# A change to a kernel

A Trainium2 kernel in raw Bass. Each change is traced through the code before it is run; then its result is given, and at the end why.

## The inputs

From the reference program:

~~~python
kernel_name = 'mk_metaformer_d2_conv_nchw1024_r4_f7f9a3'
~~~

The reference program's inputs, by name, type and shape:

~~~text
x: float32 [32, 256, 14, 14]
L0_conv_c1_centroids: float32 [64, 16, 4]
L0_conv_c1_lut: float32 [64, 16, 64]
L0_conv_c1_invt: float32 []
L0_conv_c2_centroids: float32 [64, 16, 9]
L0_conv_c2_lut: float32 [64, 16, 64]
L0_conv_c2_invt: float32 []
L0_conv_c3_centroids: float32 [16, 16, 4]
L0_conv_c3_lut: float32 [16, 16, 256]
L0_conv_c3_invt: float32 []
L0_conv_bn1_g: float32 [64]
L0_conv_bn1_b: float32 [64]
L0_conv_bn2_g: float32 [64]
L0_conv_bn2_b: float32 [64]
L0_conv_bn3_g: float32 [256]
L0_conv_bn3_b: float32 [256]
L0_ffn_router_w: float32 [32, 256]
L0_ffn_expert_weights: float32 [32, 256, 256]
L1_conv_W1: float32 [8, 16, 256]
L1_conv_b1: float32 [8, 16]
L1_conv_W2: float32 [8, 256, 16]
L1_conv_b2: float32 [8, 256]
L1_conv_Wg: float32 [8, 256]
L1_conv_bg: float32 [8]
L1_ffn_Wm: float32 [256, 256]
L1_ffn_bm: float32 [256]
L1_ffn_expert_emb: float32 [32, 16]
L1_ffn_W1: float32 [16, 32, 128]
L1_ffn_b1: float32 [16, 128]
L1_ffn_W2: float32 [16, 128, 32]
L1_ffn_b2: float32 [16, 32]
L1_ffn_Wo: float32 [256, 256]
L1_ffn_bo: float32 [256]
~~~

## The kernel

This version passes the check below. Parts that the changes do not touch are left out, as marked.

~~~python
from contextlib import ExitStack
import concourse.bass as bass
from concourse import mybir
F32 = mybir.dt.float32
F32R = mybir.dt.float32r
U32 = mybir.dt.uint32
ALU = mybir.AluOpType
ACT = mybir.ActivationFunctionType
AX = mybir.AxisListType
B, C, HH = 32, 256, 14
HW = HH * HH
IMGS = 2
CH = IMGS * HW
T = B // IMGS
SUB = 98
NSUB = CH // SUB
# ... lines 17 to 21 left out
NH, NE, HD, HID = 8, 16, 32, 128
NEG = -3.0e38
EPS_LN_C, EPS_LN_T = 1e-6, 1e-5
def wait(eng, sem, value):
    if not (isinstance(value, int) and value <= 0):
        eng.wait_ge(sem, value)
def staged(eng, front, back, count=T, slots=1, late=None):
# ... lines 29 to 46 left out
def build(nc, x, c1T, c2T, c3T, invts, lut1, lut2, lut3, bn1, bn2, bn3, routerT, w_moe,
          se_w1T, se_b1, se_w2T, se_b2, se_wgT, se_bg, wm, bm, emb, w1, b1, w2, b2, wo, bo, out):
    with ExitStack() as ctx:
        def sb(name, shape, dt=F32):
            return ctx.enter_context(nc.sbuf_tensor(name, shape, dt))
        def sem(name):
            return nc.alloc_semaphore(name=name)
# ... lines 54 to 122 left out
        s_zero, s_zf = sem("s_zero"), sem("s_zf")
# ... lines 124 to 126 left out
        s_const = sem("s_const")
        s_go = sem("s_go")
# ... lines 129 to 141 left out
        s_set = sem("s_set")
        s_iota = sem("s_iota")
        s_inv, s_cen = sem("s_inv"), [sem(f"s_cen{i}") for i in range(3)]
        s_lut = [sem(f"s_lut{i}") for i in range(3)]
# ... lines 146 to 245 left out
        class Centroids:
            def __init__(self, sb2, name, which, KP, blocks, per, groups, mask, bank):
# ... lines 248 to 258 left out
                self.small, self.w, self.cs, self.hi, self.ind = (sem(f"{name}_{x}") for x in ("small", "w", "cs", "hi", "ind"))
# ... lines 260 to 284 left out
            def indices(self, eng):
                ps = self.ps.rearrange("p (g c) -> p g c", g=self.groups)
                eng.wait_ge(self.cs, 1)
                eng.tensor_copy(self.c_hi, ps).then_inc(self.hi, 1)
                eng.wait_ge(self.hi, 1)
                eng.tensor_tensor(self.c_lo, ps, self.c_hi.bitcast(F32), ALU.subtract).then_inc(self.hi, 1)
                eng.scalar_tensor_tensor(out=self.c_tm, in0=self.c_hi.bitcast(F32), scalar=row16[:, 0:1],
                                         in1=b_sel[:, 0:self.groups], op0=ALU.mult, op1=ALU.add).then_inc(self.hi, 1)
                eng.wait_ge(self.hi, 3)
                eng.scalar_tensor_tensor(out=self.ind_w[:], in0=self.c_lo, scalar=row17[:, 0:1],
                                         in1=self.c_tm, op0=ALU.mult, op1=ALU.add).then_inc(self.ind, 1)
        class Norm:
            def __init__(self, name, eps, bank=None):
                self.eps = eps
                self.bank = psM[:] if bank is None else bank
                self.mean, self.dev, self.sqr, self.var, self.log, self.rstd, self.done = (
                    sem(f"{name}_{x}") for x in ("mean", "dev", "sqr", "var", "log", "rstd", "done"))
# ... lines 302 to 326 left out
        def bn_coefs(name, halves, P, gb):
            s = sem(f"{name}_bn")
# ... lines 329 to 353 left out
        def amm8(name, first, KP, which, lut_s, blocks, mask, Y, SR):
            per = 64 // blocks
            with phase() as c2:
# ... lines 357 to 378 left out
                S = {x: sem(f"{name}_{x}") for x in (
                    "wr", "one", "full", "frow", "xsum", "mean", "dev", "sqr", "sqs", "var", "ln", "rstd", "nrm", "vr", "nsc", "max",
                    "tr", "nmt", "sc", "exp", "z", "lz", "rec", "bc", "mul", "look", "lut", "out", "st")}
                ld = [sem(f"{name}_ld{u}") for u in range(3)]
# ... lines 383 to 691 left out
        def bn_pairs(name, gb):
            s = sem(f"{name}_bn")
# ... lines 694 to 724 left out
        s_pad0, s_pad, s_padst = sem("s_pad0"), sem("s_pad"), [sem(f"s_padst{q}") for q in range(PQ)]
# ... lines 726 to 748 left out
        with phase() as c2:
# ... lines 750 to 762 left out
            S = {x: sem(f"c_{x}") for x in (
# ... lines 764 to 837 left out
                                mm = eng.matmul(ps4[:, i, 0:HALF], b_sel[p:p + 32, 0], rzb[p:p + 32], start=True, stop=True)
                            mm.then_inc(S["bc"], 1)
                        if live(f):
                            wait(eng, S["max"], (f + 1) * NSUB)
                            for sub in range(NSUB):
                                mm = eng.transpose(psN[:, 0, sub * SUB:(sub + 1) * SUB], nm[:, sub], ident[0:SUB, 0:SUB])
                            mm.then_inc(S["tr"], 1)
                        if live(m):
                            wait(eng, S["exp"], m + 1)
                            wait(eng, S["max"], min(m + 2, T) * NSUB)
                            for i in range(4):
                                p = 32 * (2 * (i % 2) + i // 2)
                                mm = eng.matmul(psN[p:p + 32, 1, 0:HALF], z_sel[:, 2], exs[:, m % 2, i], start=True, stop=True,
                                                tile_position=(0, p))
                            mm.then_inc(S["z"], 1)
                @block.vector
                def _(eng):
                    def negmax(f, b):
                        wait(eng, S["nsc"], f * 2 + b + 1)
                        if b == 0:
                            wait(eng, S["tr"], f)
                        for h in range(2):
                            eng.tensor_reduce(nm[:, 2 * b + h, 64 * b:64 * b + 64].rearrange("p (j x) -> p j x", j=2)[:, :, 0:8],
                                              psN[0:SUB, b, h * 256:(h + 1) * 256].rearrange("p (j c k) -> p j c k", j=2, k=KC), AX.X,
                                              ALU.max, negate=True).then_inc(S["max"], 1)
                    def statistics(t):
                        wait(eng, S["out"], t + 1)
                        for o in range(2):
                            eng.bn_stats(stats[:, o, t], OUT[:, o, t])
                    K.scale(eng)
                    K.spread(eng)
                    eng.wait_ge(K.w, 2)
                    eng.tensor_copy(wb_r[:], wb.rearrange("p a k -> p (a k)")).then_inc(S["wr"], 1)
                    eng.tensor_copy(cb_r[:], cb.rearrange("p a k -> p (a k)")).then_inc(S["wr"], 1)
                    eng.wait_ge(S["one"], 2)
                    for s in range(T + 5):
                        f, l = s - 1, s - 3
                        if live(f):
                            negmax(f, 0)
                            negmax(f, 1)
                        if f == 0:
                            K.indices(eng)
                        if live(l):
                            wait(eng, S["bc"], l + 1)
                            wait(eng, S["lut"], l)
                            eng.tensor_tensor(at4[:], exs[:, l % 2], ps4[:, :, 0:HALF], ALU.mult).then_inc(S["mul"], 1)
                        if live(l - 2):
                            statistics(l - 2)
                @block.scalar
                def _(eng):
                    for s in range(T + 4):
                        n, f, m, l = s, s - 1, s - 2, s - 3
                        if live(m):
                            wait(eng, S["sc"], m + 1)
                            wait(eng, S["mul"], m - 1)
                            eng.activation(exs[:, m % 2], ps4[:, :, 0:HALF], ACT.Exp).then_inc(S["exp"], 1)
                        if live(n):
                            wait(eng, S["sc"], n - 2)
                            wait(eng, S["yr"], n - 2)
                            eng.activation(y[:, n % 3], YB[:, n], ACT.Relu, bias=bnb[:, 0:1], scale=bns[:, 0:1]).then_inc(S["y"], 1)
                        if live(l - 1):
                            wait(eng, S["lut"], l)
                            eng.activation(OUT[:, :, l - 1], psMO[:, :, 0:CH], ACT.Copy).then_inc(S["out"], 1)
                        if live(f):
                            wait(eng, S["tr"], f + 1)
                            eng.activation(nmT[:], psN[:, 0, 0:CH], ACT.Copy).then_inc(S["nmt"], 1)
                        if live(m):
                            wait(eng, S["z"], m + 1)
                            eng.activation(rzb[:], psN[:, 1, 0:HALF], ACT.Ln).then_inc(S["lz"], 1)
                            wait(eng, S["lz"], m + 1)
                            eng.activation(rzb[:], rzb[:], ACT.Exp, scale=-1.0).then_inc(S["rec"], 1)
# ... lines 909 to 915 stand in the diff
        q_wb = [sem(f"q_wb{a}") for a in range(3)]
        q_st = [sem(f"q_st{a}") for a in range(2)]
        w1_r = sb("w1_r", [128, NE, HID], F32R)
        b1_s = sb("b1_s", [HID, NE])
        b2_s = sb("b2_s", [128, 4])
        bo_s = sb("bo_s", [128, 2])
        foldm = sb("fold", [128, HD])
        rs16 = sb("rs16", [SUB, 6, NSUB * NH])
        rev16 = sb("rev16", [SUB, NE])
        rev_i = sb("rev_i", [SUB, NE], U32)
        wts = sb("wts", [128, CH])
        d_ctx = phase()
        def sbd(name, shape, dt=F32):
            return d_ctx.enter_context(nc.sbuf_tensor(name, shape, dt))
        w_moe_s = BIG
        SLOT = sbd("SLOT", [SUB, NT, 2], U32)
        P12 = sbd("P12", [SUB, NT, 2])
        EID = sbd("EID", [1, TILES], U32)
        GC = 2
        NGR = T // GC
        GS = GC * NSUB
        XB = 5
        r_ctx = ExitStack()
        def sbr(name, shape, dt=F32):
            return r_ctx.enter_context(nc.sbuf_tensor(name, shape, dt))
        router_s = sbr("router_s", [128, 2, E0])
        before = sbr("before", [SUB, SUB])
        before_r = sbr("before_r", [SUB, SUB], F32R)
        iota_i = sbr("iota_i", [SUB, E0 + TILES + 1], U32)
        rev = sbr("rev", [SUB, E0])
        tiles_f = sbr("tiles_f", [E0, TILES])
        expert_f = sbr("expert_f", [E0, 1])
        xnb = sbr("xnb", [SUB, XB, NSUB, C])
        dl = sbr("dl", [SUB, GS, E0])
        exa = sbr("exa", [SUB, GS, E0])
        am = sbr("am", [SUB, GS, E0])
        sc2 = sbr("sc2", [SUB, GS, E0])
        MK = sbr("MK", [SUB, 2, GS, E0])
        MS = sbr("MS", [SUB, GS, E0], F32R)
        MM = sbr("MM", [SUB, 2, GS, E0])
        mx = sbr("mx", [SUB, 6, GS])
        sl = sbr("sl", [SUB, 2, GS])
        rows_s = sbr("rows_s", [SUB, 2, E0])
        st = sbr("st", [E0, 2, 3])
        col = sbr("col", [E0, 8])
        vec = sbr("vec", [E0, 3])
        rhs_n = sbr("rhs_n", [E0, E0])
        rhs_v = sbr("rhs_v", [E0, 3, E0])
        owned = sbr("owned", [E0, TILES])
        pre = [at[:], rz[:]]
        psL, psP = psN[:, 0], psN[:, 1]
        tot_ps, nb_ps, rows_ps = psP[0:E0, 480:481], psP[0:E0, 481:482], psP[0:SUB, 288:288 + 2 * E0]
        D = {k: sem(f"d_{k}") for k in ("w", "set", "const", "pre", "relu", "x1", "mean", "dev", "sqr", "var", "log", "rstd", "nrm",
                                        "tr", "lgd", "ev", "dl", "exp", "top", "e2", "mask", "tot", "rank", "rhsn", "nb", "rhsv", "rows",
                                        "rowv", "slot", "own", "eid", "chain", "wm")}
        d_ld = [sem(f"d_ld{u}") for u in range(2)]
        d_sc = [sem(f"d_sc{b}") for b in range(XB)]
        def freed_by(e):
            last = 0
            for h in range(2):
                lo, hi = max(512 * e, T * CH * h), min(512 * e + 512, T * CH * (h + 1))
                if lo < hi:
                    last = max(last, (hi - 1 - T * CH * h) // CH + 1)
            return last
        def of_chunk(t):
            return V[:, :, t]
        with nc.Block() as block:
            @block.sync
            def _(eng):
                eng.dma_start(router_s[:], routerT.rearrange("(h p) e -> p h e", p=128)).then_inc(D["w"], 16)
                todo = sorted(range(E0), key=lambda e: (freed_by(e), e))
                def weights(chunks):
                    while todo and freed_by(todo[0]) <= chunks:
# ... lines 989 to 1000 left out
            def _(eng):
                eng.memset(before[:], 1.0).then_inc(D["set"], 1)
# ... lines 1003 to 1006 left out
                eng.memset(owned[:], 0.0).then_inc(D["set"], 1)
                eng.wait_ge(D["set"], 2)
                eng.affine_select(out=before[:], in_=before[:], compare_op=ALU.is_ge, fill=0.0, base=-1,
                                  pattern=[[1, SUB]], channel_multiplier=-1).then_inc(D["set"], 1)
# ... lines 1011 to 1013 left out
                eng.wait_ge(D["set"], 3)
# ... lines 1015 to 1272 left out
        X = {k: sem(f"x_{k}") for k in ("tr", "ev", "mm", "y")}
        x_ld = [sem(f"x_ld{u}") for u in range(2)]
        x_st = [sem(f"x_st{u}") for u in range(2)]
# ... lines 1276 to 1329 left out
        RT2 = 16
        EARLY = 2
# ... lines 1332 to 1338 left out
        def route_tile(r, i):
            if r < EARLY:
                return early_tile(2 + r % 2) if i == EXP else early[i]
            return rt[:, i + r % 2 if i == EXP else i]
        GATE_STORES = []
        for r in range(T):
            cuts = [r * CH] + [c for c in range(0, NTOK, UT) if r * CH < c < (r + 1) * CH] + [(r + 1) * CH]
            GATE_STORES.append([(a // UT, a % UT, a - r * CH, b - a) for a, b in zip(cuts, cuts[1:])])
        def stored_gates(r):
            return 16 * sum(len(s) for s in GATE_STORES[:r])
        def gates_ps(use):
            return ps4[:, 3, 64:64 + CH] if use < EARLY else psY[use % 2]
        def route(eng, r, steps):
# ... lines 1352 to 1355 left out
            for i in steps:
                if i == 0:
                    wait(eng, q_ex[r % 2], (r // 2 + 1) * 16)
                wait(eng, Q["rt"], r * RT2 + i)
# ... lines 1360 to 1366 left out
                    m = eng.tensor_tensor(L(EQ), L(EQ), revb, ALU.mult)
                if i in (4, 11):
                    m = eng.tensor_reduce(S_(2 if i == 4 else 3), L(EQ), AX.X, ALU.max)
                if i in (5, 12):
                    m = eng.tensor_tensor(L(M1 if i == 5 else M2), L(EQ), many(2 if i == 5 else 3), ALU.is_equal)
                if i == 6:
                    m = eng.reciprocal(S_(5), S_(4))
                if i == 7:
                    m = eng.scalar_tensor_tensor(out=L(L2), in0=L(M1), scalar=NEG, in1=L(EXP), op0=ALU.mult, op1=ALU.add)
                if i == 8:
                    m = eng.tensor_reduce(S_(1), L(L2), AX.X, ALU.max)
                if i == 13:
                    m = eng.tensor_tensor(L(M2), L(M1), L(M2), ALU.add)
                if i == 14:
                    m = eng.tensor_tensor(L(M2), L(EXP), L(M2), ALU.mult)
                if i == 15:
                    m = eng.tensor_tensor(L(M1), L(M2), many(5), ALU.mult)
                m.then_inc(Q["rt"], 1)
        def route_load(eng, r):
            wait(eng, Q["rt"], (r - 1) * RT2)
            eng.dma_start(route_tile(r, EXP).rearrange("p s e -> p (s e)"), ex_d.ap()[r]).then_inc(q_ex[r % 2], 16)
        def route_pe(eng, r, use):
            wait(eng, Q["rt"], (r + 1) * RT2)
            wait(eng, Q["got"], use if r < EARLY else use - 1)
            for s in range(NSUB):
                m = eng.transpose(gates_ps(use)[:, s * SUB:(s + 1) * SUB],
                                  route_tile(r, M1)[:, s * NH:(s + 1) * NH].rearrange("p h e -> p (h e)"), ident[0:SUB, 0:SUB])
            m.then_inc(Q["put"], 1)
        def route_copy(eng, r, use):
            wait(eng, Q["put"], use + 1)
            wait(eng, q_wst, stored_gates(r))
            eng.tensor_copy(wts[:], gates_ps(use)[:, 0:CH]).then_inc(Q["got"], 1)
        def route_store(eng, r, use):
            wait(eng, Q["got"], use + 1)
            for c, at_, off, n in GATE_STORES[r]:
                eng.dma_start(wt_d.ap()[c].rearrange("h e n -> (h e) n")[:, at_:at_ + n], wts[:, off:off + n]).then_inc(q_wst, 16)
        H = {k: sem(f"h_{k}") for k in ("w", "set", "scl", "w0", "y", "tr", "x2", "mean1", "dev1", "sq1", "var1", "log1", "rstd1", "n1",
                                        "ys", "gate", "max", "gexp", "hid", "div", "gtr", "gt", "bc", "mul", "w2", "sgx", "sig", "x3",
                                        "mean2", "dev2", "sq2", "var2", "log2", "rstd2", "n2", "lin", "hs", "hi", "lo", "lgd", "mx", "dl", "exp")}
        GB = 3
        h_g = [sem(f"h_g{b}") for b in range(GB)]
        f_hst = sem("f_hst")
        f_wst = [sem(f"f_wst{u}") for u in range(2)]
        hs_d = nc.dram_tensor("hs_d", [2, C, T * CH], F32)
        wt_d = nc.dram_tensor("wt_d", [-(-(T * CH) // 256), NH, NE, 256], F32)
        ex_d = nc.dram_tensor("ex_d", [T, SUB, NSUB * NH * NE], F32)
        HE = NH * NE
        SE_E = 8
        SC = sbd("SC", [128, T, 2, IMGS])
        gath = sbd("gath", [SUB, GB, NSUB * 2, C])
        yn = sbd("yn", [SUB, 2, NSUB, C])
        w1t = sbd("w1t", [128, 2, 128])
        wgt = sbd("wgt", [128, 2, SE_E])
        w2t = sbd("w2t", [128, C])
        b1t = sbd("b1t", [128, 1])
        b2t = sbd("b2t", [SE_E, C])
        bgt = sbd("bgt", [1, SE_E])
        gate = sbd("gate", [IMGS, 2, SE_E])
        gs = sbd("gs", [IMGS, 3])
        gT = sbd("gT", [SE_E, IMGS])
        hid = sbd("hid", [128, IMGS])
        sg = sbd("sg", [128, 2, IMGS])
        wm_s = sbd("wm_s", [128, 2, C])
        bm_s = sbd("bm_s", [128, 2])
        embd = sbd("embd", [128, 4, NE])
        dlf = sbd("dlf", [SUB, NSUB * NH, NE])
        exf = sbd("exf", [SUB, 2, NSUB * NH, NE])
        mxf = sbd("mxf", [SUB, NSUB * NH])
        hs = BIG[:, 2 * T * CH:2 * T * CH + 4 * CH].rearrange("p (u h c) -> p u h c", u=2, h=2)
        hs_r = xs.bitcast(F32R)
        sq2, rs2 = ex, at[:, 0]
# ... lines 1438 to 1445 stand in the diff
            return row.unsqueeze(1).to_broadcast([128, 2, CH])
        with nc.Block() as block:
            @block.sync
            def _(eng):
                for dst, src in ((w1t[:], se_w1T.rearrange("(h p) e -> p h e", p=128)), (wgt[:], se_wgT.rearrange("(h p) e -> p h e", p=128)),
                                 (w2t[:], se_w2T), (b1t[:], se_b1), (b2t[:], se_b2), (bgt[:], se_bg),
                                 (wm_s[:], wm.rearrange("(h p) e -> p h e", p=128)), (bm_s[:], bm)):
                    eng.dma_start(dst, src).then_inc(H["w"], 16)
                eng.wait_ge(H["set"], 1)
                for q in range(4):
                    eng.dma_start(embd[32 * q:32 * q + 32, q], emb).then_inc(H["w"], 16)
                for q in range(4):
                    eng.dma_start(w1_s[32 * q:32 * q + 32], w1).then_inc(Q["w"], 16)
                eng.dma_start(b1_s[:], b1).then_inc(Q["w"], 16)
                eng.dma_start(b2_s[:], b2).then_inc(Q["w"], 16)
                eng.dma_start(bo_s[:], bo).then_inc(Q["w"], 16)
                for c in range(T):
                    wait(eng, H["lo"], c + 1)
                    for i in range(2):
                        eng.dma_start(hs_d.ap()[i].rearrange("(h p) (t c) -> t p h c", h=2, t=T)[c], hs_r[:, i].bitcast(F32)).then_inc(f_hst, 16)
                    wait(eng, H["exp"], c + 1)
                    eng.dma_start(ex_d.ap()[c], exf[:, c % 2].rearrange("p s e -> p (s e)")).then_inc(f_wst[c % 2], 16)
                    if 2 <= c < 2 + EARLY:
# ... lines 1469 to 1481 stand in the diff
                eng.iota(rev_i[:], pattern=[[-1, NE]], base=NE, channel_multiplier=0).then_inc(Q["set"], 1)
                eng.wait_ge(Q["set"], 1)
                eng.tensor_copy(rev16[:], rev_i[:]).then_inc(Q["set"], 1)
                eng.memset(foldm[:], 0.0).then_inc(Q["set"], 1)
                for r in range(4):
                    eng.wait_ge(Q["set"], r + 3)
                    eng.affine_select(out=foldm[:], in_=foldm[:], compare_op=ALU.not_equal, fill=1.0,
                                      base=-32 * r, pattern=[[-1, HD]], channel_multiplier=1).then_inc(Q["set"], 1)
                def gather(c):
                    wait(eng, H["w0"], c - GB + 1)
                    wait(eng, H["y"], 2 * (c - GB + 1))
                    for s in range(NSUB):
                        for j in range(2):
                            eng.indirect_dma_start(gath[:, c % GB, 2 * s + j], None, yg_d.ap(),
                                                   bass.IndirectOffsetOnAxis(ap=SLOT[:, c * NSUB + s, j:j + 1], axis=0)).then_inc(h_g[c % GB], 16)
                def split(c):
                    wait(eng, H["hs"], c + 1)
                    wait(eng, f_hst, c * 32)
                    eng.tensor_copy(hs_r[:, 0], hs[:, c % 2]).then_inc(H["hi"], 1)
                    wait(eng, H["hi"], c + 1)
                    eng.tensor_tensor(hs_r[:, 1], hs[:, c % 2], hs_r[:, 0].bitcast(F32), ALU.subtract).then_inc(H["lo"], 1)
                LEAD = 8
                for c in range(T + LEAD):
                    if live(c):
                        gather(c)
                    if live(c - LEAD):
                        split(c - LEAD)
            @block.vector
            def _(eng):
                def weigh_second(c):
                    wait(eng, h_g[c % GB], (c // GB + 1) * 16 * NSUB * 2)
                    wait(eng, H["w0"], c + 1)
                    for s in range(NSUB):
                        m = eng.scalar_tensor_tensor(out=yn[:, c % 2, s], in0=gath[:, c % GB, 2 * s + 1],
                                                     scalar=P12[:, c * NSUB + s, 1:2], in1=yn[:, c % 2, s],
                                                     op0=ALU.mult, op1=ALU.add)
                        if s % 2 == 1:
                            m.then_inc(H["y"], 1)
                def add_experts(c):
                    wait(eng, H["tr"], c + 1)
                    eng.tensor_tensor(V[:, :, c], V[:, :, c], psN[:, :, 0:CH], ALU.add).then_inc(H["x2"], 1)
                def deviation_1(c):
                    wait(eng, H["mean1"], c + 1)
                    eng.tensor_tensor(OUT[:, :, c], V[:, :, c], both(psM[:, 0:CH]), ALU.subtract).then_inc(H["dev1"], 1)
                def normalise_1(c):
                    wait(eng, H["rstd1"], c + 1)
                    eng.tensor_tensor(OUT[:, :, c], OUT[:, :, c], both(rs[:]), ALU.mult).then_inc(H["n1"], 1)
                    wait(eng, H["n1"], c + 1)
                    eng.tensor_reduce(YS[:, c], OUT[:, :, c].rearrange("p h (b w) -> p h b w", b=IMGS), AX.X, ALU.add).then_inc(H["ys"], 1)
                def gate_max(c):
                    wait(eng, H["gate"], c + 1)
                    eng.tensor_reduce(gs[:, 0:1], gate_ps, AX.X, ALU.max, negate=True).then_inc(H["max"], 1)
                def gate_share(c):
                    wait(eng, H["gexp"], c + 1)
                    eng.reciprocal(gs[:, 2:3], gs[:, 1:2]).then_inc(H["div"], 1)
                    wait(eng, H["div"], 2 * c + 1)
                    eng.tensor_scalar(gate[:, 1], gate[:, 0], gs[:, 2:3], None, ALU.mult).then_inc(H["div"], 1)
                def gate_hidden(c):
                    wait(eng, H["bc"], c + 1)
                    wait(eng, H["hid"], c + 1)
                    eng.tensor_tensor(hid[:], hid[:], bc_ps, ALU.mult).then_inc(H["mul"], 1)
                def excite(c):
                    wait(eng, H["sgx"], c + 1)
                    eng.tensor_scalar(sg[:], sg[:], 1.0, None, ALU.add).then_inc(H["sig"], 1)
                    wait(eng, H["sig"], 2 * c + 1)
                    eng.reciprocal(SC[:, c], sg[:]).then_inc(H["sig"], 1)
                    wait(eng, H["sig"], 2 * c + 2)
                    for h in range(2):
                        for b in range(IMGS):
                            w_ = slice(b * HW, (b + 1) * HW)
# ... lines 1552 to 1572 left out
                for s in range(1, T + 7):
# ... lines 1574 to 1595 left out
                    if s == 3:
                        eng.wait_ge(Q["w"], 7 * 16)
                        eng.tensor_copy(w1_r[:], w1_s[:]).then_inc(Q["hi"], 1)
                    if s in (4, 5):
                        eng.wait_ge(Q["hi"], 1)
                        rows = slice(32 if s == 4 else 96, 64 if s == 4 else 128)
                        eng.tensor_tensor(w1_r[rows], w1_s[rows], w1_r[rows].bitcast(F32), ALU.subtract).then_inc(Q["hi"], 1)
                        eng.wait_ge(Q["set"], 2)
                    if s in EARLY_STEPS:
                        r, steps = EARLY_STEPS[s]
                        route(eng, r, steps)
                        if steps[-1] == RT2 - 1:
                            route_copy(eng, r, r)
            @block.scalar
            def _(eng):
# ... lines 1611 to 1650 left out
                def sigmoid_exp(c):
                    wait(eng, H["w2"], c + 1)
# ... lines 1653 to 1681 left out
            def _(eng):
# ... lines 1683 to 1729 left out
                def gate_out(c):
# ... lines 1731 to 1735 left out
                    m.then_inc(H["w2"], 1)
                def linear(c):
                    wait(eng, H["n2"], c + 1)
                    wait(eng, H["hs"], c)
                    for m_ in range(2):
                        for h in range(2):
                            m = eng.matmul(ps4[:, m_, 0:CH], wm_s[:, h, m_ * 128:(m_ + 1) * 128], vv[:, c % 2, h],
                                           start=(h == 0), stop=(h == 1))
                    m.then_inc(H["lin"], 1)
                def logits(c):
                    wait(eng, H["hs"], c + 1)
                    wait(eng, H["dl"], c)
                    for s in range(NSUB):
                        for m_ in range(2):
                            dst = psL[:, s * HE + m_ * 64:s * HE + m_ * 64 + 64]
                            m = eng.matmul(dst, hs[:, c % 2, m_, s * SUB:(s + 1) * SUB],
                                           embd[:].rearrange("p a e -> p (a e)"), start=True, stop=True)
                    m.then_inc(H["lgd"], 1)
                eng.wait_ge(H["w"], 16 * 12)
                eng.wait_ge(H["scl"], 1)
                for s in range(1, T + 7):
                    if live(s - 2):
                        mean_1(s - 2)
                    if live(s - 6):
                        linear(s - 6)
                    if live(s - 2):
                        wait(eng, H["dev1"], s - 1)
                    if live(s - 4):
                        gate_out(s - 4)
                    if live(s - 2):
                        variance_1(s - 2)
                    if live(s - 3):
                        gate_in(s - 3)
                    if live(s - 1):
                        turn(s - 1)
                    if live(s - 5):
                        variance_2(s - 5)
                    if live(s - 3):
                        gate_turn(s - 3)
                    if live(s - 6):
                        logits(s - 6)
                    if live(s - 3):
                        gate_spread(s - 3)
                    if live(s - 4):
                        mean_2(s - 4)
                    if s in EARLY_STEPS:
                        r, steps = EARLY_STEPS[s]
                        if steps[-1] == RT2 - 1:
                            route_pe(eng, r, r)
        d_ctx.close()
        BLK = 512
        UNITS = [(UT * (w // 2), UT, 4 * (w % 2), 4) for w in range(2 * (NTOK // UT))]
        UNITS.append((NTOK // UT * UT, NTOK % UT, 0, NH))
        NU = len(UNITS)
        NG = 4 * NU
        NB = 2
        PARTS = [(c * UT, min(UT, NTOK - c * UT)) for c in range(-(-NTOK // UT))]
        hid = BIG[:, 0:16 * BLK].rearrange("p (m c) -> p m c", m=8)
        gacc = BIG[:, 16 * BLK:20 * BLK].rearrange("p (a c) -> p a c", a=2)
        gsum = BIG[:, 20 * BLK:24 * BLK].rearrange("p (a c) -> p a c", a=2)
        wb = BIG[:, 24 * BLK:30 * BLK].rearrange("p (a c) -> p a c", a=3)
        fin = BIG[:, 30 * BLK:30 * BLK + 2 * UT].rearrange("p (a c) -> p a c", a=2)
        comb = ex[:].rearrange("p h c -> p (h c)")[:, 0:2 * UT].rearrange("p (a c) -> p a c", a=2)
        w2_s = sb("w2_s", [HID, NE, HD])
        wo_s = sb("wo_s", [128, 2, C])
        x_r = sb("x_r", [128, 2, NB * BLK], F32R)
        ps_ctx.close()
        psA = [ctx.enter_context(nc.psum_tensor(f"psA{a}", [128, NB * BLK], F32)) for a in range(3)]
        psY = [ctx.enter_context(nc.psum_tensor(f"psY{a}", [128, BLK], F32)) for a in range(2)]
        rt = sb("rt", [SUB, 6, NSUB * NH, NE])
        FOLD = {4 * w + 6: w for w in range(NU)}
        LAST = {8 * c + 11 + m_: (c, m_) for c in range(len(PARTS) - 1) for m_ in range(2)}
        LAST.update({4 * NU + 3 + m_: (len(PARTS) - 1, m_) for m_ in range(2)})
        NEEDED = [8 * ((CH * r) // UT) for r in range(T)]
        ROUTE, STEPS, LOADS = {}, {}, {}
        PACE = 12
# ... lines 1812 to 1817 stand in the diff
            for i in range(RT2):
                STEPS.setdefault(over + i * PACE // RT2, []).append((r, i))
        SLOTS = 4 * NU + 5
        EXTRAS, EXTRA_USE, BLOCK_USE, uses = {}, {}, {}, EARLY
        for k in range(SLOTS):
            EXTRAS[k] = [kind for kind, table in (("last", LAST), ("route", ROUTE), ("fold", FOLD)) if k in table]
            for kind in EXTRAS[k]:
                EXTRA_USE[kind, k] = uses
                uses += 1
# ... lines 1827 to 1832 stand in the diff
        for tok, n in PARTS:
            cuts = [tok] + [c for c in range(0, NTOK, HW) if tok < c < tok + n] + [tok + n]
            STORES.append([(a // HW, a % HW, a - tok, b - a) for a, b in zip(cuts, cuts[1:])])
        def stored(c):
            return 16 * sum(len(s) for s in STORES[:c])
        def tokens(c):
            tok, n = PARTS[c]
            return V[:].rearrange("p h t c -> p h (t c)")[:, :, tok:tok + n]
        def heads_load(eng, w):
            wait(eng, Q["mm1"], 16 * (w - 1))
            tok, n, head, heads = UNITS[w]
            for r in range(4):
                eng.dma_start(x_r[32 * r:32 * r + 32, w % 2, 0:heads * n].bitcast(F32).rearrange("p (q c) -> p q c", q=heads),
                              hs_d.ap()[r // 2, 32 * head:32 * (head + heads), tok:tok + n].rearrange(
                                  "(q p) c -> p q c", q=heads)).then_inc(q_stk[w % 2], 16)
        def gates_load(eng, g):
            wait(eng, Q["got"], done_group(g - 3))
            tok, n, head, heads = UNITS[g // 4]
            for e in range(4):
                src = wt_d.ap()[tok // UT, head:head + heads, g % 4 * 4 + e, 0:n]
                eng.dma_start(wb[32 * e:32 * e + 32, g % 3].rearrange("p (q c) -> p q c", q=heads),
                              src.partition_broadcast(32)).then_inc(q_wb[g % 3], 16)
        with nc.Block() as block:
# ... lines 1856 to 1862 stand in the diff
                for k in range(SLOTS):
                    if k % 4 == 0 and k // 4 + 1 < NU:
                        heads_load(eng, k // 4 + 1)
                    for r in LOADS.get(k, ()):
                        route_load(eng, r)
                    if k in ROUTE:
                        route_store(eng, ROUTE[k], EXTRA_USE["route", k])
                    if k + 2 < NG:
                        wait(eng, q_wst, stored_gates(sum(need <= k + 2 for need in NEEDED)))
                        gates_load(eng, k + 2)
                    if k in LAST:
                        c, m_ = LAST[k]
                        wait(eng, Q["got"], EXTRA_USE["last", k] + 1)
                        for image, at_, off, n in STORES[c]:
                            eng.dma_start(out[image, m_ * 128:(m_ + 1) * 128, at_:at_ + n],
                                          fin[:, m_, off:off + n]).then_inc(q_st[m_], 16)
                for m_ in range(2):
                    eng.wait_ge(q_st[m_], stored(len(PARTS)))
            @block.gpsimd
            def _(eng):
                for w in range(NU):
                    for g in range(1, 4):
                        a = 3 * w + g - 1
                        wait(eng, Q["got"], done_group(4 * w + g))
                        wait(eng, Q["acc"], a)
                        eng.tensor_tensor(gacc[:, w % 2], gacc[:, w % 2], gsum[:, a % 2], ALU.add).then_inc(Q["acc"], 1)
            @block.tensor
            def _(eng):
                def first(m):
                    w = m // 16
                    if m % 16 == 0:
                        wait(eng, q_stk[w % 2], (w // 2 + 1) * 64)
                    wait(eng, Q["gel"], m - 2)
                    for b in range(NB):
                        mm = eng.matmul(psA[m % 3][:, b * BLK:(b + 1) * BLK], w1_r[:, m % 16],
                                        x_r[:, w % 2, b * BLK:(b + 1) * BLK], start=True, stop=True)
                    mm.then_inc(Q["mm1"], 1)
                def second(g, b):
                    use = BLOCK_USE[g, b]
                    wait(eng, Q["gel"], 4 * g + 4)
                    wait(eng, Q["got"], use - 1)
                    for e in range(4):
                        mm = eng.matmul(psY[use % 2][32 * e:32 * e + 32, :], w2_s[:, g % 4 * 4 + e],
                                        hid[:, (4 * g + e) % 8, b * BLK:(b + 1) * BLK], start=True, stop=True,
                                        tile_position=(0, 32 * e))
                    mm.then_inc(Q["put"], 1)
                def fold(w, use):
                    tok, n, head, heads = UNITS[w]
                    wait(eng, Q["acc"], 3 * w + 3)
                    wait(eng, Q["got"], use - 1)
                    for q in range(heads):
                        mm = eng.matmul(psY[use % 2][q % 4 * 32:q % 4 * 32 + 32, q // 4 * n:(q // 4 + 1) * n], foldm[:],
                                        gacc[:, w % 2, q * n:(q + 1) * n], start=True, stop=True,
                                        tile_position=(0, q % 4 * 32))
                    mm.then_inc(Q["put"], 1)
                def last(c, m_, use):
                    n = PARTS[c][1]
                    wait(eng, Q["got"], max(use - 1, EXTRA_USE["fold", 4 * min(2 * c + 1, NU - 1) + 6] + 1))
                    for h in range(2):
                        mm = eng.matmul(psY[use % 2][:, 0:n], wo_s[:, h, m_ * 128:(m_ + 1) * 128], comb[:, h, 0:n],
                                        start=(h == 0), stop=(h == 1))
# ... lines 1924 to 1930 stand in the diff
                        if e == 0 and "last" in EXTRAS[k]:
                            last(*LAST[k], EXTRA_USE["last", k])
                        if e == 0 and "route" in EXTRAS[k]:
                            route_pe(eng, ROUTE[k], EXTRA_USE["route", k])
# ... lines 1935 to 1941 stand in the diff
                eng.preload_act_table_set("gelu_and_others")
                for m in range(4 * NG):
                    if m % 4 == 0:
                        wait(eng, Q["put"], done_group(m // 4 - 2))
                    wait(eng, Q["mm1"], m + 1)
                    eng.activation(hid[:, m % 8], psA[m % 3][:], ACT.Gelu,
                                   bias=b1_s[:, m % 16:m % 16 + 1]).then_inc(Q["gel"], 1)
            @block.vector
            def _(eng):
                def weigh(g, b):
                    use = BLOCK_USE[g, b]
                    w = g // 4
                    if b == 0:
                        wait(eng, q_wb[g % 3], (g // 3 + 1) * 64)
                    if g % 4 == 0:
                        dst = gacc[:, w % 2, b * BLK:(b + 1) * BLK]
                        if b == 0 and w > 1:
                            wait(eng, Q["put"], EXTRA_USE["fold", 4 * w - 2] + 1)
                    else:
                        a = 3 * w + g % 4 - 1
                        dst = gsum[:, a % 2, b * BLK:(b + 1) * BLK]
                        if b == 0:
                            wait(eng, Q["acc"], a - 1)
                    wait(eng, Q["put"], use + 1)
                    eng.scalar_tensor_tensor(out=dst, in0=psY[use % 2][:], scalar=b2_s[:, g % 4:g % 4 + 1],
                                             in1=wb[:, g % 3, b * BLK:(b + 1) * BLK], op0=ALU.add,
                                             op1=ALU.mult).then_inc(Q["got"], 1)
                def combine(w, use):
                    tok, n, head, heads = UNITS[w]
                    wait(eng, Q["put"], use + 1)
                    dst = comb[:, 0:2, 0:n] if heads == NH else comb[:, w % 2, 0:n]
                    src = psY[use % 2][:, 0:2 * n].rearrange("p (a c) -> p a c", a=2) if heads == NH else psY[use % 2][:, 0:n]
                    eng.tensor_copy(dst, src).then_inc(Q["got"], 1)
                def finish(c, m_, use):
                    n = PARTS[c][1]
                    wait(eng, Q["put"], use + 1)
                    wait(eng, q_st[m_], stored(c))
                    eng.scalar_tensor_tensor(out=fin[:, m_, 0:n], in0=psY[use % 2][:, 0:n], scalar=bo_s[:, m_:m_ + 1],
                                             in1=tokens(c)[:, m_], op0=ALU.add, op1=ALU.add).then_inc(Q["got"], 1)
                for k in range(SLOTS):
                    if "last" in EXTRAS[k]:
                        finish(*LAST[k], EXTRA_USE["last", k])
                    if "route" in EXTRAS[k]:
                        route_copy(eng, ROUTE[k], EXTRA_USE["route", k])
                    if "fold" in EXTRAS[k]:
                        combine(FOLD[k], EXTRA_USE["fold", k])
                    for b in range(NB if 0 < k <= NG else 0):
                        weigh(k - 1, b)
                    for r, i in STEPS.get(k, ()):
                        route(eng, r, (i,))
def arrays(i):
    import numpy as np
    a = {k: np.asarray(v) for k, v in i.items()}
    ac = np.ascontiguousarray
    r = {}
    r["x"] = a["x"].reshape(B, C, HW)
    r["c1T"] = ac(a["L0_conv_c1_centroids"].transpose(0, 2, 1)).reshape(C, KC)
    r["c2T"] = ac(a["L0_conv_c2_centroids"].reshape(8, 8, KC, 9).transpose(1, 3, 0, 2)).reshape(72, 8, KC)
    r["c3T"] = ac(a["L0_conv_c3_centroids"].transpose(0, 2, 1)).reshape(WID, KC)
    r["invts"] = np.stack([a[f"L0_conv_c{n}_invt"].reshape(()) for n in (1, 2, 3)]).reshape(1, 3)
    r["lut1"] = a["L0_conv_c1_lut"].reshape(-1, WID)
    r["lut2"] = a["L0_conv_c2_lut"].reshape(-1, WID)
    r["lut3"] = a["L0_conv_c3_lut"].reshape(-1, C)
    for n in (1, 2, 3):
        r[f"bn{n}"] = np.stack([a[f"L0_conv_bn{n}_g"], a[f"L0_conv_bn{n}_b"]], 1)
    r["routerT"] = ac(a["L0_ffn_router_w"].T)
    r["w_moe"] = a["L0_ffn_expert_weights"]
    r["se_w1T"] = ac(a["L1_conv_W1"].reshape(128, C).T)
    r["se_b1"] = a["L1_conv_b1"].reshape(128, 1)
    r["se_w2T"] = ac(a["L1_conv_W2"].transpose(0, 2, 1)).reshape(128, C)
# ... lines 2012 to 2019 left out
    r["w2"] = ac(a["L1_ffn_W2"].transpose(1, 0, 2))
    r["b2"] = ac(a["L1_ffn_b2"].reshape(4, 4 * HD).T)
    r["wo"] = a["L1_ffn_Wo"]
    r["bo"] = ac(a["L1_ffn_bo"].reshape(2, 128).T)
    return r
def kernel(**inputs):
# ... lines 2026 to 2031 left out
    args = [nc.dram_tensor(k, v.shape, _mybir.dt.from_np(v.dtype), kind="ExternalInput").ap() for k, v in ins.items()]
    args.append(nc.dram_tensor("out", (B, C, HW), _mybir.dt.float32, kind="ExternalOutput").ap())
# ... lines 2034 to 2036 left out
~~~

## The check

Each version is built for the chip and then run in the instruction-level simulator with its race detector on. The run must end, and the outputs must be finite and agree with the reference within bounds. A version can fail by a data race, a semaphore race, a deadlock, NaN or inf, wrong values, a read of memory that it has not written, or a refusal by the build. The simulator fills memory that was never written with NaN and refuses most reads of bytes that still belong to an earlier tile.

## Change 1, to the kernel above

~~~diff
--- before.py
+++ after.py
@@ -909,7 +909,7 @@
         bn_coefs("c", 2, 128, gb3)
         NT = T * NSUB
         yg_d = nc.dram_tensor("yg_d", [TILES * ROWS, C], F32)
-        Q = {k: sem(f"q_{k}") for k in ("w", "wo", "set", "hi", "mm1", "gel", "put", "got", "acc", "rt")}
+        Q = {k: sem(f"q_{k}") for k in ("w", "w2", "wo", "set", "hi", "mm1", "gel", "put", "got", "acc", "rt")}
         q_wst = sem("q_wst")
         q_ex = [sem(f"q_ex{a}") for a in range(2)]
         q_stk = [sem(f"q_stk{a}") for a in range(2)]
@@ -1438,8 +1438,7 @@
         psL, psE = ps4[0:SUB, 2], ps4[:, 3]
         gate_ps, hid_ps, gt_ps, bc_ps = psE[0:IMGS, 0:SE_E], psE[:, 16:16 + IMGS], psE[0:SE_E, 32:32 + IMGS], psE[:, 48:48 + IMGS]
         sg_ps = psM[:, 448:448 + 2 * IMGS]
-        EARLY_STEPS = {T - 1: (0, range(0, 2)), T: (0, range(2, 4)), T + 1: (0, range(4, 8)), T + 2: (0, range(8, 12)),
-                       T + 3: (0, range(12, 16)), T + 4: (1, range(0, 5)), T + 5: (1, range(5, 10)), T + 6: (1, range(10, 16))}
+        EARLY_STEPS = {9 + r * 6 + i // 3: (r, range(i, min(i + 3, RT2))) for r in range(EARLY) for i in range(0, RT2, 3)}
         def live(c):
             return 0 <= c < T
         def both(row):
@@ -1469,13 +1468,13 @@
                         eng.wait_ge(f_wst[c % 2], 16)
                         eng.wait_ge(Q["hi"], 3)
                         eng.dma_start(route_tile(c - 2, EXP).rearrange("p s e -> p (s e)"), ex_d.ap()[c - 2]).then_inc(q_ex[c % 2], 16)
-                    if c == T - 1:
-                        route_store(eng, 0, 0)
+                    if c in (9, 15):
+                        r = c // 15
+                        wait(eng, q_wst, stored_gates(r))
+                        route_store(eng, r, r)
                 eng.wait_ge(f_hst, T * 32)
                 for u in range(2):
                     eng.wait_ge(f_wst[u], T // 2 * 16)
-                eng.wait_ge(q_wst, stored_gates(1))
-                route_store(eng, 1, 1)
             @block.gpsimd
             def _(eng):
                 eng.memset(embd[:], 0.0).then_inc(H["set"], 1)
@@ -1812,6 +1811,8 @@
         over = 4 * NU
         for r in reversed(range(EARLY, T)):
             over = min(over, NEEDED[r] - 6)
+            while over + 2 in FOLD or over + 2 in LAST:
+                over -= 1
             ROUTE[over + 2] = r
             over -= PACE
             LOADS[over - 2] = [r]
@@ -1827,6 +1828,8 @@
             for b in range(NB if 0 < k <= NG else 0):
                 BLOCK_USE[k - 1, b] = uses
                 uses += 1
+        def apart(k):
+            return not EXTRAS[k] or (EXTRAS[k] == ["fold"] and k + 1 not in LAST)
         def done_group(g):
             return BLOCK_USE[g, NB - 1] + 1 if g >= 0 else 0
         STORES = []
@@ -1856,7 +1859,7 @@
             @block.sync
             def _(eng):
                 heads_load(eng, 0)
-                eng.dma_start(w2_s[:], w2).then_inc(Q["wo"], 16)
+                eng.dma_start(w2_s[:], w2).then_inc(Q["w2"], 16)
                 gates_load(eng, 0)
                 gates_load(eng, 1)
                 eng.dma_start(wo_s[:], wo.rearrange("(h p) e -> p h e", p=128)).then_inc(Q["wo"], 16)
@@ -1924,7 +1927,9 @@
                     mm.then_inc(Q["put"], 1)
                 for k in range(SLOTS):
                     if k == 1:
-                        eng.wait_ge(Q["wo"], 32)
+                        eng.wait_ge(Q["w2"], 16)
+                    if k == min(LAST):
+                        eng.wait_ge(Q["wo"], 16)
                     for e in range(4):
                         if k < NG:
                             first(4 * k + e)
@@ -1935,7 +1940,7 @@
                         if e == 2 and "fold" in EXTRAS[k]:
                             fold(FOLD[k], EXTRA_USE["fold", k])
                         for b in range(NB if 0 < k <= NG else 0):
-                            if e == (2 + b if EXTRAS[k] in ([], ["fold"]) else 2):
+                            if e == (2 + b if apart(k) else 2):
                                 second(k - 1, b)
             @block.scalar
             def _(eng):
~~~

### Trace

1. The diff in order.
 - Q gains the key "w2".
 - EARLY_STEPS is now a comprehension. Routing of chunks 0 and 1 moves to other values of s, using the early tiles, `wts`, and `ps4[:, 3, 64:456]`.
 - The sync loop stores gates at c = 9 and c = 15, replacing c = T-1 and the tail. It touches `wt_d`, `q_wst` and Q["got"].
 - A `while` loop lowers `over`, moving the keys of ROUTE, LOADS and STEPS.
 - `apart(k)` is new and selects where `second` is issued.
 - The w2_s load signals Q["w2"]. Tensor waits Q["w2"] at k = 1 and Q["wo"] at `min(LAST)`.

2. Sizes. T = 16, CH = 392, NSUB = 4. NTOK is 16*392 = 6272. UT is 256, because `wt_d` has last dimension 256 and is indexed by `tok // UT`, and because a unit of four heads must fill NB*BLK = 1024. NU = 2*24 + 1 = 49, NG = 196, SLOTS = 201.

3. EARLY_STEPS by hand. For r = 0, i = 0, 3, .., 15 gives s = 9..14, the last being range(15, 16). For r = 1, s = 15..20. All lie in `range(1, T + 7)`, which ends at 22, and no key is repeated. At s = 14 and s = 20 `steps[-1]` is 15, so route_pe and route_copy are issued once per r.

4. Can vector at s = 9 hang on q_ex[0]? The load is issued by sync at c = 2 after H["lo"] >= 3 and H["exp"] >= 3. Tensor issues `logits(s - 6)` for chunk 2 at s = 8. split(2) follows gather(10), which needs H["y"] >= 16, that is chunks 0 to 7. Tensor's turn(8) belongs to s = 9, so those chunks should be weighed by then. The vector and scalar lines that make dl and exp are left out. The slack is smaller than before, but nothing printed shows a cycle.

5. PSUM bank 3 at s = 14. It also holds gate_ps, hid_ps, gt_ps and bc_ps, which are live in this part of the loop. route_pe waits `Q["rt"]` >= 16 from vector, and vector then waits Q["put"] in route_copy, so the transposes and vector's reads cannot overlap. The next writer of psE is gate_in(12) at s = 15. It comes after tensor's `wait(eng, H["dev1"], s - 1)`, the value 14, which vector gives only after route_copy. The columns 64..455 and 0..49 are disjoint, so bc_ps data survives. Scalar's reads of hid_ps are in left-out lines. The two engines look separated as far as the print goes.

6. Gate stores. GATE_STORES[0] has cuts 0, 256, 392: two stores, 32. Sync at c = 9 waits q_wst >= 0 and Q["got"] >= 1, which comes from s = 14. Vector at s = 20 waits q_wst >= 32 in route_copy, which needs sync to reach c = 9 and so exp of chunk 9 (logits at s = 15). At c = 15, r = 15 // 15 = 1: sync waits q_wst >= 32, then Q["got"] >= 2. No circle. The removed tail wait is replaced by that wait.

7. Q["w2"] and Q["wo"]. Each now receives exactly 16 from one DMA. `min(LAST)` is 11, and `last` is first issued at k = 11, after the wait. w2_s is first read by second(0, b) at k = 1, after its own wait. Both uses are covered, and one semaphore per load is stricter than the shared one.

8. The route schedule, run by hand. FOLD keys are 4w + 6, so 2 mod 4. LAST keys are 8c + 11 and 8c + 12 for c < 24, so 3 and 4 mod 8, plus 199 and 200.
 - r = 15: NEEDED = 8*(5880 // 256) = 176, so over = min(196, 170) = 170. 172 = 8*20 + 12 is in LAST. over = 169: 171 is in LAST. over = 168: 170 = 4*41 + 6 is in FOLD. over = 167: 169 is free. ROUTE[169] = 15, over = 155, LOADS[153].
 - r = 14: NEEDED = 168, min(155, 162) = 155, 157 is free. ROUTE[157], over = 143.
 - Each further step subtracts 12, and over + 2 alternates between 1 and 5 mod 8, always odd, so it is never a FOLD or LAST key.

9. Does any later `NEEDED[r] - 6` change the descent? The bounds for r = 13 down to 2 are 146, 138, 122, 114, 98, 90, 74, 66, 50, 42, 26, 18. The values reached are 143, 131, 119, 107, 95, 83, 71, 59, 47, 35, 23, 11. None binds. So at r = 2, over = 11, ROUTE[13] = 2, then `over -= PACE` gives -1.

10. For r = 2, therefore, `LOADS[over - 2] = [r]` writes LOADS[-3]. STEPS keys are -1 + i*12//16: i = 0 and i = 1 land on key -1, i = 2 lands on 0, and i = 15 on 10. Before the change the descent was 170 - 12*13 = 14 at r = 2, then 2, giving LOADS[0] and STEPS[2..13]. It had no slack, and the loop has taken three slots from it.

11. Who reads a negative key? Sync runs `for k in range(SLOTS)` with `LOADS.get(k, ())`, and vector runs `for k in range(SLOTS)` with `STEPS.get(k, ())`. Both start at 0. Before sync's loop there are heads_load, two gates_load calls and the weight loads, with no route_load. So ex_d[2] is never loaded, and steps 0 and 1 of chunk 2 are never emitted. Python raises nothing for unused dictionary keys.

12. Follow vector at k = 0. Nothing is in EXTRAS[0] and `0 < k` is false, so the first instruction is route(eng, 2, (2,)). It runs `wait(eng, Q["rt"], r * RT2 + i)`, the value 34. Q["rt"] is incremented only by `m.then_inc(Q["rt"], 1)` in route. The early steps gave 2*16 = 32. The steps that would give 33 and 34 are missing, and every later route step waits behind this one on vector's in-order queue. The value stays at 32 for ever.

13. Consequences: vector never reaches weigh(0, 0), so Q["got"] stays at 2. Tensor's second calls then block on `Q["got"]` >= use - 1, scalar blocks on Q["mm1"], and sync blocks on Q["got"]. Nothing else can free vector.

14. apart(k), briefly. It is false on slots with last or route, and on a fold slot followed by a LAST slot. The order of second(k-1, 0) and (k-1, 1) at e = 2 or 3 still follows the use numbers: extras, then blocks. No fault there.

15. Weighing. The left-out vector and scalar lines leave a small doubt about an earlier event at s = 9 or s = 14. The missing steps for chunk 2 are certain on every schedule, from printed lines alone. The forecast is a hang in the last block, with vector waiting for Q["rt"] >= 34 while it holds 32.

Verdict before the run: it deadlocks (chance of passing: 2 in 100).

### Result

The version deadlocked.

~~~text
DeadlockException: Deadlock detected!
simulate(): machine quiescent with 28 timeline(s) still parked — deadlock:
  Core 0: DVE waits for an instruction of its own.
  The program has branches, so an instruction said to be still to come may never run.
  Core 0: DVE is stuck at I-21941 (TensorTensor, kernel.py:1365): q_rt (Sem132) is 32 and must be >= 34. DVE I-21941 (TensorTensor, kernel.py:1365) would add 1, but DVE is stuc
~~~

## Trying a fix

Steps 8 to 12 found it: DVE's `q_rt` 32, wanted 34, is step 2 of chunk 2 behind steps 0 and 1 keyed -1. The message ends cut. A repair can return the `while` loop's lost slots; raising the cap keeps `PACE` and collision avoidance.

~~~diff
--- before.py
+++ after.py
@@ -1811,5 +1811,5 @@
         over = 4 * NU
         for r in reversed(range(EARLY, T)):
-            over = min(over, NEEDED[r] - 6)
+            over = min(over, NEEDED[r] - 4)
             while over + 2 in FOLD or over + 2 in LAST:
                 over -= 1
~~~

Chunk 15 gets ROUTE[173]; each earlier chunk sits 12 slots lower, down to ROUTE[17], LOADS[1] and STEPS 3 to 13 or 14 for chunk 2. All ROUTE keys are 1 or 5 mod 8, clear of FOLD and LAST. Every store precedes its gate load, at NEEDED - 2, by at least one slot. The new risk is that tighter margin, or a race in the moved early routing that the hang hid; neither shows a cycle in print. Chance of passing: 86 in 100.

The patched version passed the check.

The run confirms that the hang is gone; the patched version was not run on a chip. The patch cures the fault: chunk 2's load and steps 0 and 1 are emitted again, and every line of the change stays. For chunk 15 it leaves one slot between the store and its gate load, `ROUTE[173]` against 174; the kernel before the change had two (172), and the version that hung had five (169). "STEPS 3 to 13 or 14" should end at 14, since 3 + 15*12//16 is 14. Nothing guards against a negative key in another schedule.

## Why change 1 failed

The rule comes from the code: only vector's own `route` increments `Q["rt"]`, and the loops that emit its steps and loads start at 0, so every key has to be at least 0. Before the change the descent ended at 2, with its load at slot 0, which protected these lines with nothing to spare. A chip would hang too (not run), since the instructions are absent from the program and the wait cannot be met.

The trace in hindsight. The forecast was right, and by the real cause. Steps 8 to 10 decided it, and step 12 gave the exact wait. The recount of the old schedule in step 10 also holds. The last clause of step 7 is false: the old wait for `Q["wo"]` >= 32 at k = 1 needed both loads in full, so the new wait, for `w2_s` alone at k = 1, is looser there, not stricter. It is still enough, because `wo_s` is first read after its own wait at k = 11. The failing run settles that the early routing in steps 4 and 6 did not hang there, since vector had reached the wait for `Q["rt"]` >= 34 in the last block, and the patched version passes with those lines unchanged. Step 5's separation in bank 3 of `ps4` rested partly on left-out vector and scalar lines; the patched version shows no conflict in the simulator, which settles nothing about a chip.

To carry over. When a change shifts a schedule built backwards into dictionaries that are read by `range(...)` and `.get(k, ())`, run the descent to its last entry and check that every key is at least 0, the load keys and the step keys separately.
